# A change to a kernel

A Trainium2 kernel in raw Bass. Each change is traced through the code before it is run; then its result is given, and at the end why.

## The inputs

The reference program's inputs, by name, type and shape:

~~~text
x: float32 [512, 512]
src: int32 [16384]
dst: int32 [16384]
edge_type_4: int32 [16384]
edge_weight: float32 [16384]
L0_gnn_W: float32 [512, 512]
L0_gnn_b: float32 [512]
L0_gnn_diffusion_weights: float32 [4]
L1_gnn_W_self: float32 [512, 512]
L1_gnn_b_self: float32 [512]
L1_gnn_W_rel: float32 [4, 512, 512]
L1_gnn_b_rel: float32 [4, 512]
L1_gnn_ln1_g: float32 [512]
L1_gnn_ln1_b: float32 [512]
L1_gnn_ln2_g: float32 [512]
L1_gnn_ln2_b: float32 [512]
L1_gnn_W_ffn1: float32 [512, 1024]
L1_gnn_b_ffn1: float32 [1024]
L1_gnn_W_ffn2: float32 [1024, 512]
L1_gnn_b_ffn2: float32 [512]
L2_gnn_weight: float32 [512, 512]
L2_gnn_bias: float32 [512]
L3_gnn_Wl1: float32 [512, 512]
L3_gnn_bl1: float32 [512]
L3_gnn_Wr1: float32 [512, 512]
L3_gnn_Wl2: float32 [512, 512]
L3_gnn_bl2: float32 [512]
L3_gnn_Wr2: float32 [512, 512]
~~~

## The kernel

This version passes the check below. Parts that the changes do not touch are left out, as marked.

~~~python
from contextlib import ExitStack
import concourse.bass as bass
from concourse import mybir
F32 = mybir.dt.float32
F32R = mybir.dt.float32r
BF16 = mybir.dt.bfloat16
F16 = mybir.dt.float16
I32 = mybir.dt.int32
ALU = mybir.AluOpType
ACT = mybir.ActivationFunctionType
AX = mybir.AxisListType
PE, DVE = mybir.EngineType.PE, mybir.EngineType.DVE
P = 128
N = 512
D = 512
E = 16384
R = 4
NT = N // P
KT = D // P
CH = E // P
V = 3
# ... lines 22 to 25 left out
COLS = DB + TAIL
# ... lines 27 to 34 left out
OUT_R = R + 1
F1 = 2 * D
GT = F1 // P
# ... lines 38 to 46 left out
def gnn_program(nc, x_in, src_in, dst_in, typ_in, wgt_in, w0_in, b0_in, dw_in, wself_in, bself_in, wrel_in, brel_in,
                g1_in, be1_in, g2_in, be2_in, wf1_in, bf1_in, wf2_in, bf2_in, w2_in, b2_in,
                wl1_in, bl1_in, wr1_in, wl2_in, bl2_in, wr2_in, out):
    with ExitStack() as keep:
        def sem(name):
            return keep.enter_context(nc.semaphore(name))
        def sb(name, shape, dt):
            return keep.enter_context(nc.sbuf_tensor(name, shape, dt))
        wall = sb("wall", [P, OUT_R, NT, N], F32)
        x = sb("x", [P, NT, D], F32)
        ident = sb("ident", [P, P], F32)
        ones = sb("ones", [P, P], F32)
        banks = keep.enter_context(nc.psum_tensor("bank", [P, 8, 512], F32))
# ... lines 60 to 67 left out
        slots = sb("slots", [P, 8, KT * D], F32)
        h = sb("h", [P, NT, D], F32)
        h_t = sb("h_t", [P, KT, N], F32)
        with ExitStack() as between:
            spare = between.enter_context(nc.sbuf_tensor("spare", [P, 3 * NT * N], F32))
        adj = sb("adj", [P, NT, N], F32R)
        hi, lo = [sb("hi0", [P, NT, D], F32R), None], [sb("lo0", [P, NT, D], F32R), None]
        cnt_r = sb("cnt_r", [P, NT, N], F32R)
        both_ways = sb("both_ways", [P, 2, N], F32)
        bias = sb("bias", [P, 6 + R, D], F32)
# ... lines 78 to 87 left out
        tails, block_out = build_matrices(nc, sem, sb, block, wall, x, ident, ones, eye, eps, slow_flag, load_flag, banks, psum, slots, h, h_t,
                       both_ways, bias, inv_cnt, hi[0], lo[0], ident_r, cnt_r, b0, dw, dw_sum, b0_loaded, dw_loaded, acc_ready, steps_summed, built, early_kept, late_kept,
                       proj_out, hi_ready, lo_ready, sym_ready, x_in, src_in, dst_in, typ_in, wgt_in, w0_in, b0_in)
        run_blocks(nc, sem, block, wall, tails, late_kept, block_out, x, ident, ones, eye, eps, load_flag, psum, slots, h, h_t, spare, adj, cnt_r, both_ways, bias,
                   inv_cnt, hi, lo, b0, dw, dw_sum, b0_loaded, dw_loaded, acc_ready, steps_summed, built, proj_out, hi_ready, lo_ready, sym_ready,
                   dw_in, wself_in, bself_in, wrel_in, brel_in,
                   g1_in, be1_in, g2_in, be2_in, wf1_in, bf1_in, wf2_in, bf2_in, w2_in, b2_in,
                   wl1_in, bl1_in, wr1_in, wl2_in, bl2_in, wr2_in, out)
def build_matrices(nc, sem, sb, block, wall, x, ident, ones, eye, eps, slow_flag, load_flag, banks, psum, slots, h, h_t,
                   both_ways, bias, inv_cnt, hi0, lo0, ident_r, cnt_r, b0, dw, dw_sum, b0_loaded, dw_loaded, acc_ready, steps_summed, built, early_kept, late_kept,
# ... lines 98 to 113 left out
    if True:
        in_bias = carver(10 * D, bias[:].rearrange("p a n -> p (a n)"))
        tails = in_bias(F32, OUT_R, NT, NB, TAIL)
        w0 = bias[:, 0:KT, :]
        e_int = in_bias(I32, 3, P)
        e_wgt = in_bias(F32, P)
        in_both = carver(2 * N, both_ways[:].rearrange("p a n -> p (a n)"))
# ... lines 121 to 123 left out
        keys_t, parts, high_i = in_inv(F16, 3, CH), in_inv(BF16, V, CH), in_inv(I32, P)
# ... lines 125 to 128 left out
        in_slots = carver(8 * KT * D, slots[:].rearrange("p a n -> p (a n)"))
# ... lines 130 to 133 left out
        in_slow = carver(8 * KT * D, slots[:].rearrange("p a n -> p (a n)"))
# ... lines 135 to 166 left out
        def _(sp):
            sp.dma_start(e_int[:, 0, :], dst_in.rearrange(chunked, e=P)).then_inc(dst_loaded, 16)
            sp.dma_start(x[:, 0, :], x_in[0:P, :]).then_inc(x_loaded[0], 16)
            sp.dma_start(e_wgt, wgt_in.rearrange(chunked, e=P)).then_inc(wgt_loaded, 16)
            halves = w0_in.rearrange("(a k p) n -> a p k n", p=P, a=2)
            sp.dma_start(w0[:, 0:KT // 2, :], halves[0]).then_inc(w0_loaded[0], 16)
            sp.dma_start(x[:, 1, :], x_in[P:2 * P, :]).then_inc(x_loaded[1], 16)
            sp.dma_start(w0[:, KT // 2:KT, :], halves[1]).then_inc(w0_loaded[1], 16)
            for t in range(2, NT):
                sp.dma_start(x[:, t, :], x_in[t * P:(t + 1) * P, :]).then_inc(x_loaded[t], 16)
            sp.dma_start(b0[:], b0_in.partition_broadcast(P)).then_inc(b0_loaded, 16)
        @block.gpsimd
        def _(pool):
            pool.memset(zeros, 0.0).then_inc(zeros_set, 1)
            pool.memset(ident[:], 0.0).then_inc(const_set, 1)
            pool.wait_ge(const_set, 1)
            pool.affine_select(out=ident[:], in_=ident[:], compare_op=ALU.not_equal, fill=1.0, base=0,
# ... lines 184 to 187 left out
            pool.memset(ones[:], 1.0).then_inc(const_ready, 1)
# ... lines 189 to 196 left out
        def _(act):
# ... lines 198 to 201 left out
            def empty(t):
                act.wait_ge(t_ready, t + 1)
                act.activation(h_t[:, :, t * P:(t + 1) * P], t_bank[t % 2].rearrange("p (k n) -> p k n", k=KT),
# ... lines 205 to 209 left out
            def root(t):
                act.wait_ge(var_ready, t + 1)
                act.activation(std[:, t:t + 1], mean_var[:, t, 1:2], ACT.Sqrt, bias=eps[:]).then_inc(std_ready, 1)
            def normalise(t):
                act.wait_ge(shift_ready, t + 1)
                act.activation(h[:, t, :], x[:, t, :], ACT.Relu, bias=shift[:, t:t + 1], scale=rstd[:, t:t + 1])\
# ... lines 216 to 233 left out
            act.activation(ident_r[:], ident[:], ACT.Copy).then_inc(ident_r_ready, 1)
# ... lines 235 to 252 left out
        def _(dve):
# ... lines 254 to 268 left out
            lo, cnt_key, kind, apart = (e_f32[:, i, :] for i in range(4))
# ... lines 270 to 278 left out
            dve.tensor_tensor(lo, src, high_i, ALU.subtract).then_inc(keys_ready, 1)
# ... lines 280 to 288 left out
            link(dve.tensor_scalar(check[:, 3:4], check[:, 0:1], float(WIDE - 1), None, ALU.is_gt),
                 dve.tensor_scalar(check[:, 4:5], check[:, 2:3], float(LATE), None, ALU.is_gt))
# ... lines 291 to 296 left out
            dve.tensor_scalar(slow_flag[:], plan_bank[:, 2 * P:2 * P + 1], 0.0, None, ALU.is_gt).then_inc(plan_ready, 1)
            link(dve.tensor_copy(parts[:, 0, :], wgt_t))
            link(dve.tensor_tensor(rest[:, 0, :], wgt_t, parts[:, 0, :], ALU.subtract))
            moments(1)
            link(dve.tensor_copy(parts[:, 1, :], rest[:, 0, :]))
            link(dve.tensor_tensor(rest[:, 1, :], rest[:, 0, :], parts[:, 1, :], ALU.subtract))
            scale_and_shift(1)
            dve.tensor_copy(parts[:, 2, :], rest[:, 1, :]).then_inc(parts_ready, 1)
# ... lines 305 to 370 left out
            with dve.If_eq(slow, 0):
# ... lines 372 to 377 left out
                for v in range(V):
                    by = chunks(parts[:, v, :], 0, slice(0, CH // 2)).unsqueeze(2).broadcast_to([P, CH // 2, R, 2])
# ... lines 380 to 401 left out
            with dve.If_ne(slow, 0):
# ... lines 403 to 414 left out
                link(dve.tensor_copy(slow_parts, parts))
# ... lines 416 to 446 left out
        def _(pe):
# ... lines 448 to 454 left out
            for i in range(3):
                ins = pe.transpose(keys_bank[:, i * P:(i + 1) * P], e_f32[:, i, :], ident[:])
# ... lines 457 to 459 left out
            pe.transpose(plan_bank[:, 0:P], e_wgt, ident[:]).then_inc(plan_t_ready, 1)
            pe.wait_ge(plan_in, 3)
            pe.wait_ge(const_ready, 3)
            pe.transpose(plan_bank[0:1, P:2 * P], off_f, ident[:]).then_inc(plan_t_ready, 1)
            pe.matmul(plan_bank[:, 2 * P:2 * P + 1], ones[:], check[:, 5:6], start=True, stop=False)
            pe.matmul(plan_bank[:, 2 * P:2 * P + 1], ones[:], check[:, 6:7], start=False, stop=True).then_inc(plan_t_ready, 1)
            def fill_h(t):
# ... lines 467 to 469 left out
                for k in range(KT):
                    ins = pe.transpose(t_bank[t % 2][:, k * P:(k + 1) * P], h[:, t, k * P:(k + 1) * P], ident[:])
# ... lines 472 to 480 left out
            for m in range(NT):
                pe.wait_ge(t_out, m + 1)
                for k in range(KT):
                    if m == 0 and k % (KT // 2) == 0:
                        pe.wait_ge(w0_loaded[k // (KT // 2)], 16)
                    ins = pe.matmul(proj_bank[m], h_t[:, k, m * P:(m + 1) * P], w0[:, k, :], start=(k == 0), stop=(k == KT - 1))
                    if k == (KT - 2 if m == 0 else KT // 2 - 1) and m + 1 < NT:
# ... lines 488 to 501 left out
            def chunk(c, at):
                s, a, j = c // G % RING, c % G // 2, c % 2
                place = flat[:, bass.ds(at, NT * OUT_R * COLS)].rearrange("p (h r d) -> p h r d", h=NT, r=OUT_R)
                low = lo_hot[:, s, a, :, j]
                pe.matmul(place[:, :, :, 0:WIDE].rearrange("p h r d -> p r h d"), low, cnt_wgt_hot[:, s, a, :, :, j],
                          start=False, stop=False, skip_group_check=True)
                for v in range(V - 1):
                    ins = pe.matmul(place[:, :, 0:R, 0:WIDE].rearrange("p h r d -> p r h d"), low, wgt_hot[:, s, v, a, :, :, j],
# ... lines 510 to 527 left out
            with pe.If_ne(slow, 0):
# ... lines 529 to 531 left out
                for i in range(2):
                    pe.transpose(keys_bank[:, i * P:(i + 1) * P], e_f32[:, i, :], ident[:]).then_inc(slow_t_ready, 1)
# ... lines 534 to 555 left out
            def tile(t):
                return slice(t * P, (t + 1) * P)
# ... lines 558 to 583 left out
def ffn_place(t):
    return FFN_TILES.index(t)
def run_blocks(nc, sem, block, wall, tails, late_kept, block_out, x, ident, ones, eye, eps, load_flag, psum, slots, h, h_t, spare, adj, cnt_r, both_ways, bias,
               inv_cnt, hi, lo, b0, dw, dw_sum, b0_loaded, dw_loaded, acc_ready, steps_summed, built, proj_out, hi_ready, lo_ready, sym_ready, dw_in, wself_in, bself_in, wrel_in, brel_in,
               g1_in, be1_in, g2_in, be2_in, wf1_in, bf1_in, wf2_in, bf2_in, w2_in, b2_in,
               wl1_in, bl1_in, wr1_in, wl2_in, bl2_in, wr2_in, out):
    with ExitStack() as ctx:
        def sb(name, shape, dt):
            return ctx.enter_context(nc.sbuf_tensor(name, shape, dt))
        def place(n, k=KT):
            return slots[:, n:n + k // KT, :].rearrange("p a (k n) -> p (a k) n", k=KT)
        wself, wrel = place(1), [place(2 + r) for r in range(R)]
        side = [slice(0, HALF), slice(HALF, N)]
        pair = [slice(0, 2), slice(2, NT)]
        in_spare = spare[:].rearrange("p (a k n) -> p a k n", k=2, n=HALF)
        rel_t = [[in_spare[:, 3 * (r % 2) + i] for i in range(3)] for r in range(R)]
        node_s = [in_spare[:, 6 + i] for i in range(3)]
        rel_step = b0[:, 0:HALF]
        def quarter(of, rows, columns):
            return of[:, pair[rows], side[columns]]
        msg = [place(6), place(7), place(0), place(1)]
# ... lines 605 to 612 stand in the diff
            return PRODUCTS * p + SAGE_ORDER[p].index(n) + 1
        def wide(n, i):
            return slots[:, n, i * 2 * N:(i + 1) * 2 * N].rearrange("p (k n) -> p k n", k=2)
        sage_t = [[wide(1, 0), wide(1, 1), wide(2, 0)], [wide(3, 0), wide(3, 1), wide(2, 1)]]
        sage_rows = [[slots[:, n, i * N:(i + 1) * N] for i in range(4)] for n in (5, 0)]
        narrow = [row[:, side[i]].rearrange("p (k n) -> p k n", k=2) for row in (b0[:], both_ways[:, 0, :], both_ways[:, 1, :]) for i in range(2)]
        sage_s = [narrow[0:3], narrow[3:6]]
        def turned_rows(ap, quarter):
            return ap.rearrange("(o i) (t q k) -> q i t o k", i=B, q=QB, k=B)[quarter]
        def sage(q, k):
            return wall[:, q, k, :]
        count = [wall[:, R, t, :] for t in range(NT)]
        with ExitStack() as between:
            wgt_sum = between.enter_context(nc.sbuf_tensor("wgt_sum", [P, NT, N], F32))
            cnt_sum = between.enter_context(nc.sbuf_tensor("cnt_sum", [P, 2, N], F32))
            by_sums = between.enter_context(nc.sbuf_tensor("by_sums", [P, 2, N], F32))
        def halves(row):
            return row.rearrange("p (k n) -> p k n", k=2)
        agg_s = [[in_spare[:, 9 + i] for i in range(3)],
                 [halves(row) for row in (by_sums[:, 0, :], by_sums[:, 1, :], slots[:, 2, 3 * N:4 * N])],
                 [halves(row) for row in (slots[:, 3, 3 * N:4 * N], slots[:, 4, 3 * N:4 * N], cnt_sum[:, 0, :])],
                 [halves(row) for row in (cnt_sum[:, 1, :], slots[:, 5, 3 * N:4 * N])] + [node_s[2]]]
        agg_msg = [[halves(slots[:, 2 + r, i * N:(i + 1) * N]) for i in range(3)] for r in range(R)]
        agg_row, agg_step = b0[:], both_ways[:, 0, 0:HALF]
        hi[1], lo[1] = sb("hi1", [P, NT, D], F32R), sb("lo1", [P, NT, D], F32R)
        bself, g1, be1, g2, be2, bf2 = (bias[:, i, :] for i in range(6))
        brel = [bias[:, 6 + r, :] for r in range(R)]
        b2, bl1, bl2 = (bias[:, 6 + i, :] for i in range(3))
        bf1 = sb("bf1", [P, GT], F32)
# ... lines 642 to 650 left out
        wself_loaded, w2_loaded = sem("wself_loaded"), sem("w2_loaded")
        wrel_loaded = [sem(f"wrel{r}_loaded") for r in range(R)]
        wf1_loaded, wf2_loaded = sem("wf1_loaded"), sem("wf2_loaded")
        sage_loaded = [sem(f"sage{q}_loaded") for q in range(4)]
        out_stored = sem("out_stored")
        wgt_add, self_biased, ffn_biased, ln2_biased = sem("wgt_add"), sem("self_biased"), sem("ffn_biased"), sem("ln2_biased")
        gcn_biased, sage_biased = sem("gcn_biased"), sem("sage_biased")
        TO_REL, MID, OUT_FFN, TO_GCN, TO_SAGE = range(5)
        NORMS = 5
        var_ready = [sem(f"var_ready{n}") for n in range(NORMS)]
        std_ready = [sem(f"std_ready{n}") for n in range(NORMS)]
        shift_ready = [sem(f"shift_ready{n}") for n in range(NORMS)]
        h_ready = [sem(f"h_ready{n}") for n in range(NORMS)]
        t_ready, t_out = sem("t_ready"), sem("t_out")
        cnt_add, cnt_ready, cnt_t_ready, adj_ready = sem("cnt_add"), sem("cnt_ready"), sem("cnt_t_ready"), sem("adj_ready")
        inv_row_ready, deg_ready, deg_root_ready, wgt_deg_ready, wgt_deg_out = (
            sem("inv_row_ready"), sem("deg_ready"), sem("deg_root_ready"), sem("wgt_deg_ready"), sem("wgt_deg_out"))
        inv_root_ready = sem("inv_root_ready")
        hop_ready, bias_weighed = sem("hop_ready"), sem("bias_weighed")
        rel_t_ready, node_s_ready = sem("rel_t_ready"), sem("node_s_ready")
        agg_s_ready, agg_msg_ready = sem("agg_s_ready"), sem("agg_msg_ready")
# ... lines 672 to 679 stand in the diff
        lower_out, out_hi, out_lo = sem("lower_out"), sem("out_hi"), sem("out_lo")
        turned = [sem(f"turned{q}") for q in range(4)]
        chain_sem = sem("run_chain")
        main, t_bank, cnt_bank, misc_bank = psum[0:4], psum[4:6], psum[6], psum[7]
        hop_bank = [None, psum[4:8], psum[0:4], psum[4:8]]
        deg_bank = psum[6]
        gcn_bank = [psum[6], psum[7], psum[0], psum[1]]
        sage_bank = [[psum[i] for i in row] for row in ((6, 7, 0, 1), (2, 3, 7, 6))]
        agg_bank = [[psum[0], psum[2], psum[1], psum[3]], [psum[6], psum[7], psum[0], psum[1]]]
        up_bank = [psum[2], psum[3], psum[2], psum[3], psum[6], psum[7], psum[6], psum[7]]
        def row(ap):
            return ap.partition_broadcast(P)
        def tiled(ap, p=P):
            return ap.rearrange("(k p) n -> p k n", p=p)
        @block.sync
        def _(sp):
            def load_turned(q, ap):
                for quarter in range(QB):
                    into = sage_raw[q][quarter * B:(quarter + 1) * B, :, :].rearrange("p t (o k) -> p t o k", k=B)
                    rows = turned_rows(ap, quarter)
                    for t in range(KT):
                        sp.dma_start(into[:, t], rows[:, t]).then_inc(sage_loaded[q], 16)
            sp.dma_start(dw[:], row(dw_in)).then_inc(dw_loaded, 16)
            sp.wait_ge(late_kept, LATE_COUNTS)
            sp.dma_start(wself, tiled(wself_in)).then_inc(wself_loaded, 16)
            sp.dma_start(wrel[0], tiled(wrel_in[0])).then_inc(wrel_loaded[0], 16)
            sp.wait_ge(built, 2)
            for to, of in ((bself, bself_in), (g1, g1_in), (be1, be1_in), (g2, g2_in), (be2, be2_in), (bf2, bf2_in)):
                sp.dma_start(to, row(of)).then_inc(rows_loaded, 16)
            sp.dma_start(wrel[1], tiled(wrel_in[1])).then_inc(wrel_loaded[1], 16)
            for r in range(R):
                sp.dma_start(brel[r], row(brel_in[r])).then_inc(rel_rows_loaded, 16)
            sp.dma_start(bf1[:], bf1_in.rearrange("(g p) -> p g", p=P), allow_slow_non_contiguous=True)\
                .then_inc(bf1_loaded, 16)
            for r in range(2, R):
                sp.dma_start(wrel[r], tiled(wrel_in[r])).then_inc(wrel_loaded[r], 16)
            sp.wait_ge(msg_ready, R * PRODUCTS)
            sp.dma_start(wf1, tiled(wf1_in)).then_inc(wf1_loaded, 16)
            sp.wait_ge(agg_ready, 2 * GROUPS)
            sp.dma_start(wf2, tiled(wf2_in)).then_inc(wf2_loaded, 16)
# ... lines 720 to 728 stand in the diff
            sp.wait_ge(out_stored, 16 * NT)
        @block.gpsimd
        def _(pool):
            def combine_rel(r):
                b11, b12, b21, b22 = (quarter(wrel[r], i, j) for i in range(2) for j in range(2))
                t1, t2, t4 = rel_t[r]
                pool.wait_ge(wrel_loaded[r], 16)
                if r >= 2:
                    pool.wait_ge(msg_ready, PRODUCTS * (r - 1))
                pool.tensor_tensor(t1, b12, b11, ALU.subtract).then_inc(rel_t_ready, 1)
                pool.wait_ge(rel_t_ready, 4 * r + 1)
                pool.tensor_tensor(t2, b22, t1, ALU.subtract).then_inc(rel_t_ready, 1)
                pool.tensor_tensor(b12, b22, b12, ALU.subtract).then_inc(rel_t_ready, 1)
                pool.wait_ge(rel_t_ready, 4 * r + 2)
                pool.tensor_tensor(t4, b21, t2, ALU.subtract).then_inc(rel_t_ready, 1)
            def combine_messages(r):
                b11, b12, b21, b22 = (quarter(msg[r], i, j) for i in range(2) for j in range(2))
                t1, t2, t4 = agg_msg[r]
                pool.wait_ge(msg_out, STEPS * (r + 1))
                pool.tensor_tensor(t1, b12, b11, ALU.subtract).then_inc(agg_msg_ready, 1)
                pool.wait_ge(agg_msg_ready, SUMS * r + 1)
# ... lines 750 to 781 left out
            pool.tensor_tensor(wgt_sum[:, 0, :], wgt_sum[:, 0, :], wgt_sum[:, 1, :], ALU.add).then_inc(wgt_add, 1)
            combine_messages(3)
            for t in range(NT):
                pool.tensor_tensor(x[:, t, :], x[:, t, :], be2, ALU.add).then_inc(ln2_biased, 1)
            for to, of in ((b2, b2_in), (bl1, bl1_in), (bl2, bl2_in)):
                pool.dma_start(to, row(of)).then_inc(late_rows_loaded, 16)
            def combine_own(layer):
                wl, wr = 2 * layer, 2 * layer + 1
                b11, b12, b21, b22 = (wall[:, q, pair[i], :] for i in range(2) for q in (wl, wr))
                t1, t2, t4 = sage_t[layer]
                pool.wait_ge(turned[wl], KT)
                pool.wait_ge(turned[wr], KT)
                pool.tensor_tensor(t1, b12, b11, ALU.subtract).then_inc(wide_t_ready, 1)
                pool.wait_ge(wide_t_ready, SUMS * layer + 1)
                pool.tensor_tensor(t2, b22, t1, ALU.subtract).then_inc(wide_t_ready, 1)
                pool.tensor_tensor(b12, b22, b12, ALU.subtract).then_inc(wide_t_ready, 1)
                pool.wait_ge(wide_t_ready, SUMS * layer + 2)
                pool.tensor_tensor(t4, b21, t2, ALU.subtract).then_inc(wide_t_ready, 1)
            def base(layer, p):
                done = 2 * layer + p + 1
                own, add = (h, [bl1, bl1]) if layer == 0 else (x, [x[:, 2 * p, :], x[:, 2 * p + 1, :]])
                pool.wait_ge(sage_sum, 2 * done - 1)
# ... lines 804 to 815 stand in the diff
            for p in range(2):
                base(0, p)
            for t in range(NT):
                pool.tensor_tensor(x[:, t, :], x[:, t, :], bl2, ALU.add).then_inc(sage_biased, 1)
            pool.wait_ge(sage_biased, NT)
            for p in range(2):
                base(1, p)
        @block.scalar
        def _(act):
            def root(n, t):
                act.wait_ge(var_ready[n], (ffn_place(t) if n == MID else t) + 1)
                act.activation(std[:, t:t + 1], mean_var[:, t, 1:2], ACT.Sqrt, bias=eps[:]).then_inc(std_ready[n], 1)
            def root_by_degree(t):
                act.wait_ge(var_ready[TO_GCN], t + 1)
                act.activation(std[:, t:t + 1], mean_var[:, t, 1:2], ACT.Sqrt, bias=eps_deg[:, t:t + 1], scale=out_deg[:, t:t + 1])\
                    .then_inc(std_ready[TO_GCN], 1)
            def norm_relu(n, t):
                act.wait_ge(shift_ready[n], t + 1)
                act.activation(h[:, t, :], x[:, t, :], ACT.Relu, bias=shift[:, t:t + 1], scale=rstd[:, t:t + 1])\
                    .then_inc(h_ready[n], 1)
            def empty(use, to, how=ACT.Copy):
                act.wait_ge(t_ready, use + 1)
                act.activation(to, t_bank[use % 2][:].rearrange("p (a n) -> p a n", n=to.shape[-1]) if len(to.shape) == 3
                               else t_bank[use % 2][:], how).then_inc(t_out, 1)
            def empty_h(what, t):
                empty(use_of(what, t), h_t[:, :, t * P:(t + 1) * P], ACT.Relu if what == H_SAGE2 else ACT.Copy)
            act.wait_ge(steps_summed, 1)
            act.wait_ge(b0_loaded, 16)
            act.activation(b0[:], b0[:], ACT.Copy, scale=dw_sum[:]).then_inc(bias_weighed, 1)
            act.wait_ge(inv_row_ready, 1)
            for i in range(1, HOPS):
                for m in range(NT):
                    act.wait_ge(hop_ready, (i - 1) * NT + m + 1)
                    act.activation(hi[i % 2][:, m, :], hop_bank[i][m][:], ACT.Copy, scale=inv_row[:, m:m + 1])\
# ... lines 850 to 852 left out
                norm_relu(TO_REL, t)
                empty_h(H_REL, t)
            def empty_ffn(t):
                at = ffn_place(t)
                empty(use_of(H_FFN, t), h_t[:, :, at * P:(at + 1) * P])
            def bend(q):
                act.wait_ge(up_ready, q + 1)
                nodes, first = side[q // (GT // 2)], 2 * q % GT
                for i in range(2):
                    g = first + i
                    act.activation(hid[:, g, nodes], up_bank[q][:, side[i]], ACT.Gelu, bias=bf1[:, g:g + 1]).then_inc(up_out, 1)
            for t in FFN_TILES[:2]:
                root(MID, t)
            for t in FFN_TILES[:2]:
                empty_ffn(t)
            act.wait_ge(deg_ready, 1)
            act.activation(deg_root[:], out_deg[:], ACT.Sqrt).then_inc(deg_root_ready, 1)
            for t in FFN_TILES[2:]:
                root(MID, t)
            act.wait_ge(bf1_loaded, 16)
            for q in range(GT):
# ... lines 874 to 885 stand in the diff
            keep_near(0)
            keep_near(2)
            def keep_first(layer, p):
                act.wait_ge(sage_ready[layer], made(p, P1))
                act.activation(sage_rows[p][0], sage_bank[p][0][:], ACT.Copy).then_inc(first_kept, 1)
            def keep_upper(layer, p):
                act.wait_ge(sage_ready[layer], made(p, P2))
                act.activation(hi[layer][:, 2 * p, :], sage_bank[p][0][:], ACT.Copy).then_inc(out_hi, 1)
            def keep_lower(layer, p):
                act.wait_ge(lower_out, 2 * layer + p + 1)
                act.activation(hi[layer][:, 2 * p + 1, :], sage_rows[p][3], ACT.Copy).then_inc(out_hi, 1)
            root(TO_SAGE, 0)
            norm_relu(TO_SAGE, 0)
            root(TO_SAGE, 1)
            empty_h(H_SAGE1, 0)
            norm_relu(TO_SAGE, 1)
            root(TO_SAGE, 2)
            empty_h(H_SAGE1, 1)
            norm_relu(TO_SAGE, 2)
            keep_first(0, 0)
            root(TO_SAGE, 3)
# ... lines 907 to 921 left out
        def _(dve):
# ... lines 923 to 941 left out
            def eye_of(t):
                return eye[:, N - P - t * P:2 * N - P - t * P]
            def symmetric(t):
                dve.wait_ge(sym_ready, t + 1)
                dve.scalar_tensor_tensor(adj[:, t, :], psum[t], 0.0, eye_of(t), ALU.is_gt, ALU.add,
                                         accum_out=row_sum[:, t:t + 1]).then_inc(adj_ready, 1)
            def split_projection(m):
                dve.wait_ge(proj_out, m + 1)
                dve.tensor_tensor(lo[0][:, m, :], h[:, m, :], hi[0][:, m, :].bitcast(F32), ALU.subtract).then_inc(lo_ready, 1)
# ... lines 951 to 957 left out
            dve.wait_ge(adj_ready, NT)
# ... lines 959 to 978 left out
            for i in range(1, HOPS):
                if i == 2:
                    finish_build()
                for m in range(NT):
                    dve.wait_ge(hi_ready, i * NT + m + 1)
                    dve.scalar_tensor_tensor(lo[i % 2][:, m, :], hop_bank[i][m][:], inv_row[:, m:m + 1],
                                             hi[i % 2][:, m, :].bitcast(F32), ALU.mult, ALU.subtract).then_inc(lo_ready, 1)
# ... lines 986 to 995 left out
            def keep_self(m):
                dve.wait_ge(self_ready, m + 1)
                dve.wait_ge(self_biased, m + 1)
                dve.tensor_tensor(h[:, m, :], main[m][:], h[:, m, :], ALU.add).then_inc(self_out, 1)
# ... lines 1000 to 1031 left out
            p16, p6, p74, p53 = (bank[:].rearrange("p (k n) -> p k n", k=2) for bank in main)
# ... lines 1033 to 1078 left out
            def out_degrees():
                for t in range(NT):
                    link(dve.tensor_scalar(both_ways[:, t % 2, :], count[t], 0.0, None, ALU.is_gt))
                    link(dve.tensor_reduce(out_deg[:, t:t + 1], both_ways[:, t % 2, :], AX.X, ALU.add))
# ... lines 1083 to 1098 left out
                dve.tensor_tensor(agg_step, p7[:, left], agg_row[:, right], ALU.add).then_inc(agg_out, 1)
                dve.wait_ge(agg_out, out_of + 3)
                dve.scalar_tensor_tensor(halves(lower), agg_step.unsqueeze(1).broadcast_to([P, 2, HALF]), lower_by, halves(lower),
                                         ALU.mult, ALU.add).then_inc(agg_out, 1)
                dve.wait_ge(agg_ready, done + 3)
                dve.tensor_tensor(agg_row[:, right], p45[:, right], agg_row[:, right], ALU.add).then_inc(agg_out, 1)
                dve.wait_ge(agg_out, out_of + 4)
                dve.scalar_tensor_tensor(lower, p45[:], lower_by, lower, ALU.mult, ALU.add).then_inc(agg_out, 1)
                dve.wait_ge(agg_out, out_of + 5)
                dve.scalar_tensor_tensor(upper, agg_row, upper_by, upper, ALU.mult, ALU.add).then_inc(agg_out, 1)
                dve.wait_ge(agg_out, out_of + 6)
                norm_ffn(p + 2)
                dve.wait_ge(agg_ready, done + 4)
                dve.wait_ge(agg_out, out_of + 7)
                dve.scalar_tensor_tensor(upper, p23[:], upper_by, upper, ALU.mult, ALU.add).then_inc(agg_out, 1)
                dve.wait_ge(agg_out, out_of + 8)
                norm_ffn(p)
                if p == 0:
                    out_degrees()
            dve.wait_ge(deg_root_ready, 1)
            dve.reciprocal(inv_root[:], deg_root[:]).then_inc(inv_root_ready, 1)
# ... lines 1120 to 1129 stand in the diff
            for m in range(NT):
                dve.wait_ge(down_ready, m + 1)
                dve.wait_ge(ffn_biased, ffn_place(m) + 1)
                dve.tensor_tensor(h[:, m, :], main[m][:], h[:, m, :], ALU.add).then_inc(down_out, 1)
                dve.wait_ge(down_out, m + 1)
                moments(OUT_FFN, m, h[:, m, :])
# ... lines 1136 to 1144 stand in the diff
                dve.wait_ge(gcn_hi, m + 1)
                dve.scalar_tensor_tensor(lo[1][:, m, :], h[:, m, :], 0.0, hi[1][:, m, :].bitcast(F32), ALU.max, ALU.subtract)\
                    .then_inc(gcn_lo, 1)
            for k in (1, 3):
                dve.wait_ge(near_ready, k + 1)
                dve.tensor_copy(h_t[:, k, :], main[k][:]).then_inc(odd_near_out, 1)
            dve.wait_ge(inv_root_ready, 1)
            def sum_nodes(layer, p):
                a11, a12, a21, a22 = (h_t[:, pair[i], (2 * p + j) * P:(2 * p + j + 1) * P] for j in range(2) for i in range(2))
                s1, s2, s4 = sage_s[p]
                made_so_far = SUMS * (2 * layer + p)
                dve.wait_ge(t_out, use_of((H_SAGE1, H_SAGE2)[layer], 2 * p + 1) + 1)
                dve.tensor_tensor(s1, a21, a22, ALU.add).then_inc(sage_s_ready, 1)
                dve.wait_ge(sage_s_ready, made_so_far + 1)
                dve.tensor_tensor(s2, s1, a11, ALU.subtract).then_inc(sage_s_ready, 1)
                dve.tensor_tensor(a21, a11, a21, ALU.subtract).then_inc(sage_s_ready, 1)
                dve.wait_ge(sage_s_ready, made_so_far + 2)
                dve.tensor_tensor(s4, a12, s2, ALU.subtract).then_inc(sage_s_ready, 1)
            for m in range(NT):
                dve.wait_ge(gcn_ready, m + 1)
                dve.wait_ge(gcn_biased, m + 1)
                dve.scalar_tensor_tensor(x[:, m, :], gcn_bank[m][:], inv_root[:, m:m + 1], x[:, m, :], ALU.mult, ALU.add)\
                    .then_inc(gcn_out, 1)
                dve.wait_ge(gcn_out, m + 1)
# ... lines 1169 to 1172 left out
            def split_upper(layer, p):
                dve.wait_ge(out_hi, NT * layer + 2 * p + 1)
                dve.tensor_tensor(lo[layer][:, 2 * p, :], sage_bank[p][0][:], hi[layer][:, 2 * p, :].bitcast(F32), ALU.subtract)\
                    .then_inc(out_lo, 1)
            def split_lower(layer, p):
                dve.wait_ge(out_hi, NT * layer + 2 * p + 2)
                dve.tensor_tensor(lo[layer][:, 2 * p + 1, :], sage_rows[p][3], hi[layer][:, 2 * p + 1, :].bitcast(F32),
                                  ALU.subtract).then_inc(out_lo, 1)
            for layer in range(2):
                own = (h, x)[layer]
                if layer == 1:
                    sum_nodes(layer, 0)
                for p in range(2):
# ... lines 1186 to 1200 left out
                    dve.tensor_tensor(own[:, 2 * p + 1, :], p53[:], own[:, 2 * p + 1, :], ALU.add).then_inc(own_sum, 1)
# ... lines 1202 to 1208 left out
                    dve.tensor_tensor(own[:, 2 * p, :], p53[:], own[:, 2 * p, :], ALU.add).then_inc(own_sum, 1)
                dve.wait_ge(own_sum, 4 * layer + 4)
                for m in range(NT):
                    dve.wait_ge(mean_ready[layer], m + 1)
                    dve.scalar_tensor_tensor(own[:, m, :], main[m][:], inv_in[:, m:m + 1], own[:, m, :], ALU.mult, ALU.add)\
                        .then_inc(sage_out[layer], 1)
        @block.tensor
        def _(pe):
            slow = load_flag(pe, PE)
            def fill(use, blocks):
                if use >= 2:
                    pe.wait_ge(t_out, use - 1)
                for i, b in enumerate(blocks):
                    ins = pe.transpose(t_bank[use % 2][:, i * P:(i + 1) * P], b, ident[:])
                ins.then_inc(t_ready, 1)
            def fill_h(what, t, ready):
                pe.wait_ge(ready, (ffn_place(t) if what == H_FFN else t) + 1)
                fill(use_of(what, t), [h[:, t, k * P:(k + 1) * P] for k in range(KT)])
            def transposed(what, t):
                pe.wait_ge(t_out, use_of(what, t) + 1)
            def product(bank, pairs, start=True, stop=True):
                for i, (left, right) in enumerate(pairs):
                    ins = pe.matmul(bank, left, right, start=start and i == 0, stop=stop and i == len(pairs) - 1)
                return ins
            def tile(t):
                return slice(t * P, (t + 1) * P)
            def rows_by(weight, m):
                return [(h_t[:, k, tile(m)], weight[:, k, :]) for k in range(KT)]
            def transpose_counts(tiles):
                for t in tiles:
                    if t >= 2:
                        pe.wait_ge(adj_ready, NT + t - 1)
                    bank = misc_bank if t % 2 else cnt_bank
                    for s in range(NT):
                        ins = pe.transpose(bank[:, tile(s)], count[s][:, tile(t)], ident[:])
                    ins.then_inc(cnt_t_ready, 1)
            pe.wait_ge(block_out, KEPT)
            for i in range(1, HOPS + 1):
                src = (i - 1) % 2
                def hop(m, s):
                    ins = product(hop_bank[i][m][:], [(adj[:, s, tile(m)], part[src][:, s, :]) for part in (hi, lo)],
# ... lines 1250 to 1254 left out
                for s in range(NT):
                    if i == 1:
                        pe.wait_ge(adj_ready, s + 1)
# ... lines 1258 to 1265 left out
            for m in range(NT):
                transposed(H_REL, m)
                pairs = rows_by(wself, m)
                product(main[m][:], pairs[:KT // 2], stop=False)
                if m + 1 < NT:
                    fill_h(H_REL, m + 1, h_ready[TO_REL])
                product(main[m][:], pairs[KT // 2:], start=False).then_inc(self_ready, 1)
# ... lines 1273 to 1280 left out
            for r in range(R):
# ... lines 1282 to 1284 left out
                if r == 2:
                    pe.wait_ge(cnt_add, 2)
                    for m in range(NT):
                        ins = product(deg_bank[:, NT + m:NT + m + 1], [(cnt_sum[:, 0, tile(m)], ones[:, 0:1])])
# ... lines 1289 to 1294 left out
                block_product(main[0], a11, b11, True)
# ... lines 1296 to 1299 left out
                block_product(main[1], s2, t2, True)
# ... lines 1301 to 1305 left out
                block_product(main[2], a21, b12, True)
                if r > 0:
                    pe.wait_ge(msg_out, before + 8)
                block_product(main[3], s1, t1, True)
                pe.wait_ge(msg_out, now + 1)
                block_product(main[0], a12, b21, False)
                pe.wait_ge(msg_out, now + 3)
                pe.wait_ge(rel_t_ready, 4 * r + 4)
                block_product(main[2], a22, t4, False)
                pe.wait_ge(msg_out, now + 4)
                block_product(main[3], s4, b22, False)
# ... lines 1317 to 1322 left out
            def agg_product(p, n, r):
                place = [(0, 0), (0, 1), (1, 0), (2, 1), (2, 0), (3, 0), (3, 1)][n]
                into = agg_bank[p][place[0]][:, side[place[1]]]
# ... lines 1326 to 1335 left out
            for r in range(R):
# ... lines 1337 to 1346 left out
                if r == 1:
                    pe.wait_ge(wgt_add, NT * (R - 1) + 3)
                    for m in range(NT):
                        ins = product(deg_bank[:, m:m + 1], [(wgt_sum[:, 0, tile(m)], ones[:, 0:1])])
# ... lines 1351 to 1362 left out
            def up(q):
                nodes, first = side[q // (GT // 2)], 2 * q % GT
                for i in range(2):
                    g = first + i
                    ins = product(up_bank[q][:, side[i]], [(wf1[:, k, tile(g)], h_t[:, k, nodes]) for k in range(KT)])
                ins.then_inc(up_ready, 1)
            pe.wait_ge(wf1_loaded, 16)
            pe.wait_ge(agg_out, ADDS)
            transposed(H_FFN, FFN_TILES[1])
            for q in range(GT):
                if q == GT // 2:
                    transposed(H_FFN, FFN_TILES[3])
                    pe.wait_ge(agg_out, ADDS + 3)
                if q % 4 >= 2:
                    pe.wait_ge(up_out, 2 * (q - 1))
                up(q)
                if q < 2:
                    fill_h(H_FFN, FFN_TILES[2 + q], h_ready[MID])
            pe.wait_ge(wf2_loaded, 16)
            pe.wait_ge(agg_out, 2 * ADDS)
            for m in range(NT):
# ... lines 1384 to 1407 stand in the diff
                    if m == 0:
                        pe.wait_ge(odd_near_out if k % 2 else even_near_out, k // 2 + 1)
                    if (m, k) in ((2, 2), (3, 2)):
                        fill_h(H_SAGE1, m - 2, h_ready[TO_SAGE])
                    ins = pe.matmul(gcn_bank[m][:], h_t[:, k, tile(m)], w2[:, k, :], start=(k == 0), stop=(k == KT - 1))
                ins.then_inc(gcn_ready, 1)
            def sage_product(layer, p, n):
                a11, a12, a21, a22 = (h_t[:, pair[i], tile(2 * p + j)] for j in range(2) for i in range(2))
                b11, b12, b21, b22 = (wall[:, q, pair[i], :] for i in range(2) for q in (2 * layer, 2 * layer + 1))
                s1, s2, s4 = sage_s[p]
                t1, t2, t4 = sage_t[layer]
                left, right = {P1: (a11, b11), P2: (a12, b21), P6: (s2, t2), P7: (a21, b12), P5: (s1, t1), P4: (a22, t4), P3: (s4, b22)}[n]
                into = sage_bank[p][{P1: 0, P2: 0, P6: 1, P7: 2, P4: 2, P5: 3, P3: 3}[n]]
                for k in range(2):
                    ins = pe.matmul(into[:], left[:, k, :], right[:, k, :], start=(n in (P1, P6, P7, P5) and k == 0), stop=False,
                                    skip_group_check=True)
                ins.then_inc(sage_ready[layer], 1)
            def sage_products(layer, p, between):
                so_far = 2 * layer + p
                summed = SUMS * so_far
                for n in SAGE_ORDER[p]:
                    if (layer, p) == (0, 0) and n in (P6, P7, P5):
                        pe.wait_ge(gcn_out, 2 + (P6, P7, P5).index(n))
# ... lines 1431 to 1451 left out
            def mean(layer, m, exact):
                for q in range(NT):
                    if m == 0:
                        pe.wait_ge(out_lo, NT * layer + q + 1)
                    for part in (hi[layer], lo[layer]):
                        left, right = (cnt_r, part[:, q, :]) if exact else (wall[:, R], part[:, q, :].bitcast(F32))
                        ins = pe.matmul(main[m][:], left[:, q, tile(m)], right, start=(q == 0 and part is hi[layer]),
                                        stop=(q == NT - 1 and part is lo[layer]))
# ... lines 1460 to 1467 left out
            for layer in range(2):
                what, ready = ((H_SAGE1, h_ready[TO_SAGE]), (H_SAGE2, sage_out[0]))[layer]
                pe.wait_ge(turned[2 * layer], KT)
                if layer == 0:
                    pe.wait_ge(gcn_out, 1)
# ... lines 1473 to 1506 left out
~~~

## The check

Each version is built for the chip and then run in the instruction-level simulator with its race detector on. The run must end, and the outputs must be finite and agree with the reference within bounds. A version can fail by a data race, a semaphore race, a deadlock, NaN or inf, wrong values, a read of memory that it has not written, or a refusal by the build. The simulator fills memory that was never written with NaN and refuses most reads of bytes that still belong to an earlier tile.

## Change 1, to the kernel above

~~~diff
--- before.py
+++ after.py
@@ -605,8 +605,8 @@
         wf1 = spare[:, 0:KT * F1].rearrange("p (k n) -> p k n", k=KT)
         wf2 = place(4, GT)
         hid = place(6, GT)
-        w2 = place(0)
-        sage_raw = [place(1), place(2), place(3), spare[:, KT * N:2 * KT * N].rearrange("p (k n) -> p k n", k=KT)]
+        w2 = spare[:, KT * N:2 * KT * N].rearrange("p (k n) -> p k n", k=KT)
+        sage_raw = [place(1), place(2), place(3), place(0)]
         P1, P2, P6, P7, P5, P4, P3 = range(PRODUCTS)
         SAGE_ORDER = [[P1, P2, P6, P7, P5, P4, P3], [P1, P6, P2, P7, P5, P4, P3]]
         def made(p, n):
@@ -672,8 +672,8 @@
         self_ready, self_out, msg_ready, msg_out, agg_ready, agg_out = (
             sem("self_ready"), sem("self_out"), sem("msg_ready"), sem("msg_out"), sem("agg_ready"), sem("agg_out"))
         up_ready, up_out, down_ready, down_out = sem("up_ready"), sem("up_out"), sem("down_ready"), sem("down_out")
-        gcn_hi, gcn_lo, near_ready, even_near_out, odd_near_out, gcn_ready, gcn_out = (
-            sem("gcn_hi"), sem("gcn_lo"), sem("near_ready"), sem("even_near_out"), sem("odd_near_out"), sem("gcn_ready"), sem("gcn_out"))
+        steps_out, gcn_hi, gcn_lo, near_ready, even_near_out, odd_near_out, gcn_ready, gcn_out = (
+            sem("steps_out"), sem("gcn_hi"), sem("gcn_lo"), sem("near_ready"), sem("even_near_out"), sem("odd_near_out"), sem("gcn_ready"), sem("gcn_out"))
         wide_t_ready, sage_s_ready = sem("wide_t_ready"), sem("sage_s_ready")
         sage_ready, mean_ready, sage_out = ([sem(f"{n}{i}") for i in range(2)] for n in ("sage_ready", "mean_ready", "sage_out"))
         first_kept, sage_sum, based, own_sum = sem("first_kept"), sem("sage_sum"), sem("based"), sem("own_sum")
@@ -720,9 +720,9 @@
             load_turned(0, wl1_in)
             load_turned(1, wr1_in)
             load_turned(2, wl2_in)
+            load_turned(3, wr2_in)
+            sp.wait_ge(up_ready, GT)
             sp.dma_start(w2, tiled(w2_in)).then_inc(w2_loaded, 16)
-            sp.wait_ge(up_ready, GT)
-            load_turned(3, wr2_in)
             for m in range(NT):
                 sp.wait_ge(sage_out[1], m + 1)
                 sp.dma_start(out[m * P:(m + 1) * P, :], x[:, m, :]).then_inc(out_stored, 16)
@@ -804,12 +804,16 @@
                 pool.tensor_tensor(own[:, 2 * p, :], sage_rows[p][1], add[0], ALU.add).then_inc(based, 1)
                 pool.wait_ge(sage_sum, 2 * done)
                 pool.tensor_tensor(own[:, 2 * p + 1, :], sage_rows[p][2], add[1], ALU.add).then_inc(based, 1)
-            combine_own(0)
+            for layer in range(2):
+                combine_own(layer)
             for t in FFN_TILES:
                 pool.wait_ge(t_ready, use_of(H_FFN, t) + 1)
                 pool.tensor_tensor(h[:, t, :], h[:, t, :], bf2, ALU.add).then_inc(ffn_biased, 1)
             pool.wait_ge(late_rows_loaded, 16 * 3)
-            combine_own(1)
+            for t in range(NT):
+                own = adj[:, t, t * P:(t + 1) * P]
+                pool.wait_ge(steps_out, 2 * t + 2)
+                pool.tensor_tensor(own, own.bitcast(F32), ident[:], ALU.add).then_inc(adj_ready, 1)
             for t in range(NT):
                 pool.wait_ge(gcn_lo, t + 1)
                 pool.tensor_tensor(x[:, t, :], x[:, t, :], b2, ALU.add).then_inc(gcn_biased, 1)
@@ -874,12 +878,22 @@
                 bend(q)
                 if q < 2:
                     empty_ffn(FFN_TILES[2 + q])
+            def adjacency(t):
+                act.wait_ge(cnt_t_ready, t + 1)
+                act.activation(both_ways[:, t % 2, :], (misc_bank if t % 2 else cnt_bank)[:], ACT.Relu, bias=ones[:, 0:1], scale=-1.0)\
+                    .then_inc(steps_out, 1)
+                act.wait_ge(steps_out, 2 * t + 1)
+                act.activation(adj[:, t, :], both_ways[:, t % 2, :], ACT.Relu, bias=ones[:, 0:1], scale=-1.0).then_inc(steps_out, 1)
             for t in range(NT):
                 root(OUT_FFN, t)
+                if t == NT - 1:
+                    adjacency(3)
                 root_by_degree(t)
                 act.wait_ge(shift_ready[TO_GCN], t + 1)
                 act.activation(hi[1][:, t, :], x[:, t, :], ACT.Relu, bias=shift[:, t:t + 1], scale=rstd[:, t:t + 1])\
                     .then_inc(gcn_hi, 1)
+                if t < NT - 1:
+                    adjacency(t)
             def keep_near(k):
                 act.wait_ge(near_ready, k + 1)
                 act.activation(h_t[:, k, :], main[k][:], ACT.Copy).then_inc(even_near_out, 1)
@@ -1120,10 +1134,6 @@
             def turn(q, k):
                 dve.wait_ge(sage_loaded[q], 16 * QB * KT)
                 dve.transpose(sage(q, k), sage_raw[q][:, k, :]).then_inc(turned[q], 1)
-            def gcn_adjacency(t):
-                dve.wait_ge(cnt_t_ready, t + 1)
-                of = misc_bank if t % 2 else cnt_bank
-                dve.scalar_tensor_tensor(adj[:, t, :], of[:], 0.0, eye_of(t), ALU.is_gt, ALU.add).then_inc(adj_ready, 1)
             for q in range(4):
                 for k in range(KT):
                     turn(q, k)
@@ -1136,9 +1146,6 @@
                 dve.wait_ge(ln2_biased, m + 1)
                 link(affine_norm(OUT_FFN, m, h[:, m, :], g2, x[:, m, :], x[:, m, :]))
                 moments(TO_GCN, m, x[:, m, :])
-                if m >= 2:
-                    for t in (2 * m - 4, 2 * m - 3):
-                        gcn_adjacency(t)
                 scale_and_shift(TO_GCN, m)
                 dve.wait_ge(shift_ready[TO_GCN], m + 1)
                 link(dve.tensor_scalar(h[:, m, :], x[:, m, :], rstd[:, m:m + 1], shift[:, m:m + 1], ALU.mult, ALU.add))
@@ -1384,24 +1391,31 @@
                 at = ffn_place(m)
                 for g in range(GT):
                     pe.wait_ge(up_out, GT if m == 0 else GT + 2 * (g // 2 + 1) if m == 1 else 2 * GT)
-                    if (m, g) == (3, 0):
-                        transpose_counts(range(2))
+                    if (m, g) in ((1, 7), (2, 0)):
+                        transpose_counts(range(m - 1, m))
                     ins = pe.matmul(main[m][:], hid[:, g, tile(at)], wf2[:, g, :], start=(g == 0), stop=(g == GT - 1))
                 ins.then_inc(down_ready, 1)
-            def near(k, q):
-                ins = product(main[k][:], [(part[1][:, q, tile(k)], adj[:, q, :]) for part in (hi, lo)],
-                              start=(q == 0), stop=(q == NT - 1))
-                if q == NT - 1:
+            def near(k, q, parts):
+                ins = product(main[k][:], [(part[1][:, q, tile(k)], adj[:, q, :]) for part in parts],
+                              start=(q == 0 and hi in parts), stop=(q == NT - 1 and lo in parts))
+                if q == NT - 1 and lo in parts:
                     ins.then_inc(near_ready, 1)
+            transpose_counts(range(2, NT))
             for q in range(NT):
-                if q < 2:
-                    transpose_counts(range(q + 2, q + 3))
                 pe.wait_ge(adj_ready, NT + q + 1)
-                pe.wait_ge(gcn_lo, q + 1)
-                for k in range(KT):
-                    if q == 0:
-                        pe.wait_ge(down_out, k + 1)
-                    near(k, q)
+                if q < NT - 1:
+                    pe.wait_ge(gcn_lo, q + 1)
+                    for k in range(KT):
+                        if q == 0:
+                            pe.wait_ge(down_out, k + 1)
+                        near(k, q, (hi, lo))
+                else:
+                    pe.wait_ge(gcn_hi, NT)
+                    for k in range(KT):
+                        near(k, q, (hi,))
+                    pe.wait_ge(gcn_lo, NT)
+                    for k in range(KT):
+                        near(k, q, (lo,))
             pe.wait_ge(w2_loaded, 16)
             for m in range(NT):
                 for k in range(KT):
~~~

### Trace

1. Hunks in order.
 - `w2` moves to `spare[:, KT*N:2*KT*N]`; `sage_raw[3]` moves to `place(0)`.
 - New semaphore `steps_out`.
 - sync: `load_turned(3)` comes before `wait_ge(up_ready, GT)`, and the `w2` load after it.
 - gpsimd: `combine_own(1)` directly follows `combine_own(0)`; four diagonal adds into `adj` now increment `adj_ready`.
 - scalar: `adjacency(t)` reads bank 6 or 7 and writes `both_ways[:, t%2]`, then `adj[:, t]`.
 - vector: `gcn_adjacency` and its calls go.
 - tensor: count transposes sit at (1,7), (2,0) and after the down loop; `near` takes `parts`; q=3 runs hi for all k, then lo.

2. Does `w2` land on live bytes? `spare` holds 3·4·512 = 6144 floats, `wf1` takes 0 to 4096, and `w2` takes 2048 to 4096, the upper half of `wf1`. `up(q)` increments `up_ready` once for each q in 0..7, on its last matmul. `sp.wait_ge(up_ready, GT)` with GT = 8 is met only when every `wf1` read has completed. `rel_t` and `node_s[0:2]` lie there too, but `wf1` already overwrote them.

3. `spare` leaves its ExitStack before `adj`, `hi0` and `lo0` are allocated, so those probably alias it: `adj` on 0..2048, `hi[0]` on 2048..4096, `lo[0]` on 4096..6144. `w2` would then share bytes with `hi[0]`. The next writer is `keep_upper(0, p)`, behind `sage_ready[0]` for P2. PE increments that after all gcn matmuls in program order, and the Trainium skill's TensorE page says matmuls complete in program order. `w2` is dead by then. `adj` and `w2` do not meet in this layout.

4. Is slot 0 free when `load_turned(3)` starts? Its earlier content is `msg[2]`; the load follows `sp.wait_ge(agg_ready, 2 * GROUPS)`, the point where `w2` used to be loaded into the same slot. All agg products are over. Slot 0 next becomes `sage_rows[1]`, written by ACT after `sage_ready[0]`; PE reached that through `gcn_out`, which DVE increments after all sixteen `turn` instructions. No overlap with `wf2` (4,5) or `hid` (6,7).

5. `combine_own(1)` moved: it waits `turned[2]` and `turned[3]` at 4. Those come from DVE, whose `turn` loop precedes the down loop and needs only `sage_loaded`. The sync queue no longer gates load 3 on `up_ready`, and there is no loop through `ffn_biased`. It writes `wide(3,0)`, `wide(3,1)`, `wide(2,1)`: slot 3 is raw[2], read by turn(2); slot 2 is raw[1], covered by the `turned[1]` wait of `combine_own(0)`. `wide_t_ready` counts remain in order.

6. Are banks 6 and 7 free at (1,7)? `up_bank` uses 6 at q=4,6 and 7 at q=5,7. At m=1, g=7 the wait is `GT + 2*(7//2+1)` = 16 = all of `up_out`, since bend makes two for each of 8 q. Then `range(0,1)` transposes tile 0 into bank 6. At (2,0), `range(1,2)` puts tile 1 in bank 7. The matmul group interrupted at (1,7) is in `main[1]`, another bank.

7. Tiles 2 and 3: `transpose_counts(range(2, NT))` waits `adj_ready` ≥ 5 and ≥ 6. Value 5 follows the Pool add for t=0, which waited `steps_out` 2, and the first step of t=0 was the read of bank 6. So bank 6 has been read before tile 2. Value 6 follows `steps_out` 4, likewise for bank 7. Bank reuse by `gcn_bank` 6 and 7 follows the q=3 wait on `adj_ready` 8.

8. `both_ways[:, t%2]`: the t=0 write is after `shift_ready[TO_GCN]` ≥ 1, which DVE makes after `agg_step` and `out_degrees`. At t=2 ACT overwrites row 0 after `cnt_t_ready` 3, which came through `adj_ready` 5 from `steps_out` 2, so the earlier read is complete. t=3 is the same with 4. RAW inside a tile: `steps_out` reaches 2t+1, waited before the second activation. ACT alone increments it. Later users `sage_s` are written by DVE after an H_SAGE1 `t_out`, made by ACT after `adjacency(3)`. Whether `affine_norm` uses `both_ways` as scratch stands in omitted lines.

9. Can the engines lock? ACT t=0 reaches `adjacency(0)`, needing `cnt_t_ready` 1 from PE (1,7), which waits only on bends already queued earlier on ACT. `adjacency(1)` needs 2, from (2,0). `adjacency(2)` needs 3, which needs Pool add 0. Pool has passed its FFN biases and `late_rows_loaded`. In iteration t=3, `adjacency(3)` needs 4, behind add 1; PE issues this before any `near`. DVE m=3 needs `down_ready` 4, also made before the transposes of tiles 2 and 3. PE then waits `down_out` up to 4 at q=0; DVE m=3 needs its m=2 `gcn_hi`, which ACT makes before `adjacency(2)`. No cycle appears. Pool reaches `gcn_biased` only after add 3, but DVE asks for it only after `near_ready`, which itself needs add 3.

10. Are the values equal? count 0: Relu(1−0)=1, then Relu(1−1)=0. count 3: Relu(−2)=0, then 1. Integer counts give exactly `is_gt 0`. The identity goes to `adj[:, t, t*P:(t+1)*P]`, where `eye_of(t)` has it: its slice starts at 384−128t, so the diagonal at 384 falls at column 128t. The results 0, 1, 2 are exact. Bias `ones[:, 0:1]` is a per-partition pointer; Pool touches only SBUF, both inputs spanning all partitions.

11. Is the `adj` write ordered behind readers? PE hop reads and `wf1` reads precede `cnt_t_ready` on PE. Pool add t waits `steps_out` 2t+2, the write of row t. PE waits `adj_ready` NT+q+1. DVE's four `symmetric` increments are long complete, as `dve.wait_ge(adj_ready, NT)` shows, so old and new increments cannot mix.

12. `near` flags: q=0 with (hi, lo) gives start on hi only. q=1,2 give neither. q=3 (hi,) gives start False, stop False; (lo,) gives stop True and increments `near_ready`, in k order 0..3. `gcn_hi` ≥ 4 covers `hi[1][:,3]`, `gcn_lo` ≥ 4 covers `lo[1][:,3]`. `keep_near(0)` and `(2)` wait 1 and 3. Sums stay the same in real terms, with hi before lo within each bank.

13. Removed DVE waits on `cnt_t_ready`: DVE no longer touches banks 6 and 7 in that phase; its later `gcn_bank` reads wait `gcn_ready`. `eye_of` remains in use by `symmetric`.

14. Weighing: no fault was found. The riskiest new access is ACT's write of `both_ways` in `adjacency(2)`, closed by `pe.wait_ge(adj_ready, NT + t - 1)`; the `w2` load is closed by `sp.wait_ge(up_ready, GT)`. What remains uncertain is omitted scratch use and the builder's view of a Pool write in F32R, on which the Trainium skill does not say. The forecast is that the version passes.

Verdict before the run: it passes the check (chance of passing: 87 in 100).

### Result

The version passed the check. It also gave the right result on a Trainium2 chip.

## Why change 1 passed

A near version failed with a data race:

~~~text
PsumBankConflict: PSUM bank conflict (core 0): PE WRITE(bank) and the earlier Activation READ(bank) both use PSUM bank 6, partitions 0-31, and nothing orders them: the earlier instruction is Activation instruction #132 and engine PE is only synchronized with Activation instructions through #130.
Prior Instruction I-2315 : ACT Activation out=[dt.float32@slots_set+15104:[[16384, 128], [1, 256]]] in=[dt.float32@bank_set+3328:[[4096, 128], [1, 256]], dt.float32@bf1_set+5:[[8, 128], [1, 1]], 1, 0] func=ActivationFunctionType.Gelu  update:S[up_out]++1
[cut]
~~~

From that version to this one:

~~~diff
--- before.py
+++ after.py
@@ -1392,5 +1392,5 @@
                 for g in range(GT):
                     pe.wait_ge(up_out, GT if m == 0 else GT + 2 * (g // 2 + 1) if m == 1 else 2 * GT)
-                    if g == 0 and 1 <= m < 3:
+                    if (m, g) in ((1, 7), (2, 0)):
                         transpose_counts(range(m - 1, m))
                     ins = pe.matmul(main[m][:], hid[:, g, tile(at)], wf2[:, g, :], start=(g == 0), stop=(g == GT - 1))
~~~

The easiest place to break is the earlier count transpose into PSUM bank 6. `up_bank` gives bank 6 to q=4 and q=6, and `bend` raises `up_out` twice per q, so the last bank 6 reads are increments 13 and 14. At (1,7) the wait is `GT + 2 * (g // 2 + 1)` = 8 + 8 = 16, which covers all eight bends. Tile 1 goes to bank 7 at (2,0), where `2 * GT` is again 16.

The near version transposed tile 0 at (1,0), where the wait is only 8 + 2 = 10. The message names a Gelu with `bf1_set+5` reading `bank_set+3328`. That is g=5 and bank 6's second half (6·512 + 256), so q=6, i=1, increment 14. "Only synchronized ... through #130" matches increment 12, already waited for before `up(7)`.

The passing kernel before the change transposed at (3,0), under the wait for 16.

The rule comes from the message and the PSUM skill page: two engines may not use one bank and quadrant unordered. The near version was not run on a chip. The passing version gave the right result there.

The trace in hindsight. The forecast was right. Step 6 decided it: it recounted the wait at (1,7) as 16, against bank 6's last bend in q=6. 

Steps 3 and 8 rested partly on unprinted matter: the SBUF layout ("probably alias") and scratch use in `affine_norm`. Step 10 inferred the contents of `eye` and integer counts from code left out. The pass settles the doubt about the builder accepting the Pool write in F32R, and shows no fault in that scratch use. The chip result agrees.

To carry over. When PE work that writes a PSUM bank is moved earlier in a loop, compute the semaphore wait at the new (m, g) and compare it with the increment of the last other-engine read of that bank, not with the first use.
